# A change to a kernel

A Trainium2 kernel in Tile. Each change is traced through the code before it is run; then its result is given, and at the end why.

## The inputs

From the reference program:

~~~python
kernel_name = 'mk_adj_resnorm_d4_adj_64_d46c98'
~~~

The reference program's inputs, by name, type and shape:

~~~text
x: float32 [3327, 64]
adj: float32 [3327, 3327]
L0_gnn_W: float32 [64, 128]
L1_gnn_weight: float32 [64, 64]
L1_gnn_bias: float32 [64]
L2_gnn_W: float32 [128, 64]
L2_gnn_b: float32 [64]
L3_gnn_weight: float32 [64, 64]
L3_gnn_bias: float32 [64]
~~~

## The kernel

This version passes the check below. Parts that the changes do not touch are left out, as marked.

~~~python
from contextlib import ExitStack
import concourse.bass as bass
import concourse.tile as tile
from concourse import mybir
from concourse._compat import with_exitstack
from concourse.masks import make_identity
FP = mybir.dt.float32
BF = mybir.dt.bfloat16
I32 = mybir.dt.int32
U16 = mybir.dt.uint16
U8 = mybir.dt.uint8
AF = mybir.ActivationFunctionType
ALU = mybir.AluOpType
AX = mybir.AxisListType
PSUM = bass.MemoryType.PSUM
N = 3327
P = 128
NB = 26
NP = NB * P
D = 64
CH = 832
HC = CH // 2
NCH = NP // CH
ORDER = (0, 3, 1, 2)
GROUPS = {0: (0, 6), 3: (20, 26), 1: (6, 13), 2: (13, 20)}
ORDER2 = (2, 3, 1, 0)
GROUPS2 = {2: (13, 19), 3: (19, 26), 1: (7, 13), 0: (0, 7)}
GB = 7
PAIRS = [0, 1, 2, 3, 4, 5, 10, 11, 12, 6, 7, 8, 9]
EARLY = 9
LN_EPS = 1e-5
MIN_NORM = 1e-15
MAP_MIN = 1e-15
TANH_CLIP = 1.0 - 1e-5
N0 = 0.25
C1, C2, C3 = 0.666678, 0.39892487, 0.31451103
LN_SHIFT = 40
RSQRT_MAGIC = 1597463007.0
S_FAR = 60.0
F3 = -0.40563387
FD = -1.39663527
FB = 0.04357218
FG = 1.76325574
NEAR_SS = S_FAR * LN_EPS / (1.0 - S_FAR / D) if S_FAR < D else 1e30
MAX_NEIGH = 100
LATE_RANKS = 3
LATE_LAG = 2
# ... lines 48 to 56 left out
LATE_AT = 3
L3_ENGINES = "VSVVS"
BITS_AHEAD = 9
L3_FIRST = "VVSVSS"
L3_MADE = (6, 6, 7, 8, 9, 11, 13)
L3_LATER = 12
AHEAD3 = (4, 5)
L3_AMONG = {2: (1, 3, 5, 7, 9, 11, 12), 3: range(13)}
L3_LEFT = 16
L3_BESIDE = 12
LAST_PAIR = 3
# ... lines 68 to 82 left out
):
    nc = tc.nc
    const = ctx.enter_context(tc.tile_pool(name="const", bufs=1))
    nodes = ctx.enter_context(tc.tile_pool(name="nodes", bufs=1))
    small = ctx.enter_context(tc.tile_pool(name="small", bufs=2))
    adjp = ctx.enter_context(tc.tile_pool(name="adjp", bufs=4))
    yp = ctx.enter_context(tc.tile_pool(name="yp", bufs=2))
    w0 = const.tile([D, 2, D], FP, name="w0")
    nc.scalar.dma_start(out=w0, in_=w0t.rearrange("(t k) f -> k t f", t=2))
    ident = const.tile([P, P], FP, name="ident")
    make_identity(nc, ident)
    basis = const.tile([D, D], FP, name="basis")
# ... lines 95 to 101 left out
    def issue_after(ins, other):
        tc.add_manual_dep(
            ins.ins, other.ins.name,
            mybir.DependencyInfo(mybir.DependencyClass.NoSync, mybir.DependencyReason.DATA),
            reason="order",
        )
    def turn(t, dst, behind=None):
        m = const.tile([P, 2], FP, name="turn_m", bufs=2)[0 : t.shape[0], :]
        issued = nc.vector.tensor_reduce(m[:, 0:1], t, axis=AX.X, op=ALU.add)
        if behind is not None:
            issue_after(issued, behind)
        nc.vector.scalar_tensor_tensor(
            m[:, 1:2], m[:, 0:1], -0.125, t[:, 0:1], op0=ALU.mult, op1=ALU.add
        )
        nc.vector.tensor_scalar(m[:, 1:2], m[:, 1:2], 1.0 / 7, None, op0=ALU.mult)
        nc.vector.tensor_scalar(dst[:, 1:D], t[:, 1:D], m[:, 1:2], None, op0=ALU.add)
        return nc.vector.tensor_scalar(dst[:, 0:1], m[:, 0:1], 0.125, None, op0=ALU.mult)
    nc.vector.tensor_add(w0[:, 0, :], w0[:, 0, :], ident[0:D, 0:D])
    w0r = const.tile([D, 2, D], FP, name="w0r")
    for k in range(2):
        turned = turn(w0[:, k, :], w0r[:, k, :])
    w1s = const.tile([D, D], FP, name="w1s")
    w2s = const.tile([D, 2, D], FP, name="w2s")
    w3s = const.tile([D, D], FP, name="w3s")
    b2s = const.tile([1, D], FP, name="b2s")
    bias = {name: const.tile([P, 1, D], FP, name=f"bias_{name}") for name in ("b1", "b3")}
    def load_weights():
        nc.sync.dma_start(out=w1s, in_=w1)
        nc.sync.dma_start(out=w2s, in_=w2.rearrange("(t k) f -> k t f", t=2))
        nc.sync.dma_start(out=w3s, in_=w3)
        nc.sync.dma_start(out=b2s, in_=b2.partition_broadcast(1))
        nc.sync.dma_start(out=bias["b1"][:, 0, :], in_=b1.partition_broadcast(P))
        nc.sync.dma_start(out=bias["b3"][:, 0, :], in_=b3.partition_broadcast(P))
    sign = const.tile([P, 1], FP, name="sign")
# ... lines 136 to 138 left out
    exp_bias = const.tile([P, 1], FP, name="exp_bias")
    nc.gpsimd.memset(exp_bias, 0.5 * LN_SHIFT * 0.6931471805599453)
    ln_eps = const.tile([P, 1], FP, name="ln_eps")
    nc.gpsimd.memset(ln_eps, LN_EPS)
    far_bias = const.tile([P, 1], FP, name="far_bias")
    nc.gpsimd.memset(far_bias, FB - 0.5)
    tri = const.tile([P, P], BF, name="tri")
# ... lines 146 to 155 left out
    minus = const.tile([P, P], BF, name="minus")
    nc.gpsimd.memset(minus, -1.0)
    minus_last = const.tile([P, 1], FP, name="minus_last")
    last_bias = const.tile([P, 1], FP, name="last_bias")
# ... lines 160 to 165 left out
    nothing = const.tile([P, 1], FP, name="nothing")
    deg = const.tile([P, NB], FP, name="deg")
    ones = const.tile([P, 1], FP, name="ones")
    nc.gpsimd.memset(ones, 1.0)
    real = const.tile([P, NB], FP, name="real")
# ... lines 171 to 175 left out
    near = const.tile([P, NB], FP, name="near_nodes")
    n_near = const.tile([1, 1], I32, name="n_near")
    om = const.tile([P, NB], FP, name="om")
    scale1 = const.tile([P, NB], FP, name="scale1")
    scale2 = const.tile([P, NB], FP, name="scale2")
    w1r = const.tile([D, D], FP, name="w1r")
    wl1 = const.tile([P, D + 2], FP, name="wl1")
    wl2 = const.tile([P, 2 * D], FP, name="wl2")
    nc.gpsimd.memset(wl1, 0.0)
    nc.gpsimd.memset(wl2, 0.0)
    rank = nodes.tile([P, NCH - 1, NB, CH], U8, name="rank")
    xr = nodes.tile([P, NB, D], FP, name="xr")
    nc.gpsimd.memset(xr[:, :, 0:1], 0.0)
    sums = nodes.tile([P, NP], FP, name="sums")
    xu = nodes.tile([P, NB, D + 2], FP, name="xu")
    uw = nodes.tile([P, 2, NP], FP, name="uw")
    ut, wt = uw[:, 0, :], uw[:, 1, :]
    twice = nodes.tile([P, GB, 2, D], FP, name="twice")
    last_a = nodes.tile([P, CH], FP, name="last_a")
    last_more = nodes.tile([P, CH], U8, name="last_more")
    y_last = nodes.tile([P, GB, D], FP, name="y_last")
    ss_last = nodes.tile([P, GB], FP, name="ss_last")
# ... lines 198 to 200 left out
    def load_adj(c, jp, t=None):
        if isinstance(t, list):
            for k in range(2):
                nc.sync.dma_start(out=t[k], in_=adjt[c, 2 * jp + k])
            return t
        if t is None:
            t = adjp.tile([P, 2, CH], FP, name="adj", tag="adj")
        nc.sync.dma_start(out=t, in_=adjt[c, 2 * jp : 2 * jp + 2].rearrange("b p i -> p b i"))
        return t
    class Banks:
        def __init__(self, stack, name):
            self.pool = stack.enter_context(tc.tile_pool(name=name, bufs=1, space=PSUM))
            self.turns = [0, 1, 2]
        def pair(self, which=None):
            if which is None:
                which = self.turns.pop(0)
                self.turns.append(which)
            return self.pool.tile([P, 2, 512], FP, name=f"two{which}", tag=f"two{which}")
        def short(self):
            which = self.turns.pop(0)
            self.turns.insert(1, which)
            return self.pair(which)
        def one(self, which):
            return self.pool.tile([P, 512], FP, name=f"one{which}", tag=f"one{which}")
    def per_block(t, nb, width):
        if len(t.shape) == 3:
            t = t.rearrange("p t c -> p (t c)")
        return t[:, 0 : nb * width].rearrange("p (b f) -> p b f", f=width)
    def col(t, nb, width=D):
        return t[:, 0:nb].unsqueeze(2).to_broadcast([P, nb, width])
    def blocks_of(c, groups=GROUPS):
        return (*groups[c], groups[c][1] - groups[c][0])
    class Work:
        def __init__(self, nb, bank=None):
            self.nb, self.bank, self.tiles = nb, bank, {}
        def __call__(self, name):
            in_psum = ("root", "ss", "s", "a")
            if self.bank is None or name not in in_psum:
                if name not in self.tiles:
                    self.tiles[name] = small.tile([P, GB], FP, name=name, tag=name)
                return self.tiles[name][:, 0 : self.nb]
            k = GB * (D + in_psum.index(name))
            return self.bank[:, k : k + self.nb]
    def root_steps(v, work, result="root"):
        y, h = work("root"), work("part")
        r = y if result == "root" else work(result)
# ... lines 247 to 249 left out
        for step in range(3):
# ... lines 251 to 256 left out
            )
    def rsqrt(v, work, result="root"):
        y, h = work("root"), work("part")
        nc.vector.tensor_scalar(
            y.bitcast(I32), v.bitcast(I32), -0.5, RSQRT_MAGIC, op0=ALU.mult, op1=ALU.add
        )
        nc.vector.tensor_mul(h, v, y)
        nc.vector.tensor_mul(h, h, y)
        nc.vector.scalar_tensor_tensor(h, h, -10.0 / 3, h, op0=ALU.add, op1=ALU.mult)
        nc.vector.scalar_tensor_tensor(y, h, 5.0, y, op0=ALU.add, op1=ALU.mult)
        nc.vector.scalar_tensor_tensor(h, v, -27.0 / 1024, y, op0=ALU.mult, op1=ALU.mult)
        nc.vector.tensor_mul(h, h, y)
        r = y if result == "root" else work(result)
        nc.vector.scalar_tensor_tensor(r, h, 9.0 / 16, y, op0=ALU.add, op1=ALU.mult)
        return r
    def all_of(steps):
        while True:
            try:
                next(steps)
            except StopIteration as end:
                return end.value
    def step(steps, behind):
        issued = next(steps, None)
        if issued is None:
            return False
        if behind is not None:
            for ins in issued if isinstance(issued, list) else [issued]:
                issue_after(ins, behind)
        return True
    def sum_of_squares(y, nb, s, alone=False, sq=None, made=None):
        width = y.shape[2]
        if sq is None:
            sq = small.tile([P, GB, D], FP, name="sq", tag="sq", bufs=1)
        if alone:
            nc.vector.tensor_mul(sq[:, 0:nb, 0:width], y, y)
        else:
            squares = nc.scalar.activation(sq[:, 0:nb, 0:width], y, AF.Square)
            if made is not None:
                made.append(squares)
        return nc.vector.tensor_reduce(s, sq[:, 0:nb, 0:width], axis=AX.X, op=ALU.add)
    def variance(s, work):
        v = work("var")
        return v, nc.vector.tensor_scalar(v, s, 1.0 / D, LN_EPS, op0=ALU.mult, op1=ALU.add)
    def deviation(s, work):
        return rsqrt(variance(s, work)[0], work)
    def table_root(s, work, behind=None):
        y, h = work("root"), work("part")
        issued = nc.scalar.activation(y, s, AF.Abs_reciprocal_sqrt, bias=ln_eps, scale=1.0 / D)
        if behind is not None:
            issue_after(issued, behind)
        nc.vector.scalar_tensor_tensor(h, s, D * LN_EPS, y, op0=ALU.add, op1=ALU.mult)
        nc.vector.tensor_mul(h, h, y)
        nc.vector.scalar_tensor_tensor(y, h, -3.0 * D, y, op0=ALU.add, op1=ALU.mult)
        return y
    def table_norm(s, work):
        y, h = work("root"), work("part")
        nc.scalar.activation(y, s, AF.Abs_reciprocal_sqrt)
        nc.vector.tensor_mul(h, s, y)
        nc.vector.tensor_mul(h, h, y)
        nc.vector.scalar_tensor_tensor(h, h, -10.0 / 3, h, op0=ALU.add, op1=ALU.mult)
        nc.vector.scalar_tensor_tensor(y, h, 5.0, y, op0=ALU.add, op1=ALU.mult)
        return y
    def node_tile(name):
        return yp.tile([P, GB, D], FP, name=name, tag="y")
    def keep_sums(c, acc, row, both=False):
        for h in range(2):
            issued = (nc.vector.tensor_copy if both and h == 0 else nc.scalar.copy)(
                sums[row : row + D, bass.ds(c * CH + h * HC, HC)], acc[h * D : (h + 1) * D, 0:HC]
            )
            if h == 0:
                first = issued
        return first
    def halves(t):
        return t.rearrange("p (h c) -> p h c", h=2)
    def aggregate_pair(acc, x, a2, jp, first, last, behind=None):
        for k in (1, 0):
            a = a2[k] if isinstance(a2, list) else a2[:, k, :]
            for h in range(2):
                issued = nc.tensor.matmul(
                    acc[h * D : (h + 1) * D, 0:HC], lhsT=x[:, 2 * jp + k, 0:D],
                    rhs=a[:, bass.ts(h, HC)],
                    start=(first and k == 1), stop=(last and k == 0),
                )
                if behind is not None:
                    issue_after(issued, behind)
        return issued
    class Ranks:
        def __init__(self, rank, mp, masked):
            self.rank, self.mp, self.masked, self.after = rank, mp, masked, None
        def mask(self, jp, a2):
            mask = self.mp.tile([P, 2, CH], U16, name="mask", tag="m16").bitcast(BF)
            if isinstance(a2, list):
                for k, a in enumerate(a2):
                    issued = nc.vector.tensor_scalar(
                        mask[:, k, :], a, 0.0, None, op0=ALU.not_equal
                    )
            else:
                issued = nc.vector.tensor_scalar(mask, a2, 0.0, None, op0=ALU.not_equal)
            self.masked.append([self, jp, mask, False])
            carry(self.masked)
            return issued
    class Places:
        def __init__(self, banks):
            self.banks, self.turn = banks, 0
        def zero(self):
            t = self.free()
            self.turn = 2 - self.turn
            return t
        def one(self):
            return self.banks.pair(1)
        def free(self):
            return self.banks.pair(self.turn)
    def carry(masked):
        if not masked or masked[0][3]:
            return
        ranks, _, mask, _ = masked[0]
        masked[0][3] = True
        if ranks.after is not None:
            last = mask[P - 32 : P, 1, :]
            ranks.carried = nc.vector.scalar_tensor_tensor(
                halves(last), ranks.after[P - 32 : P, :, 0:HC], minus_last[P - 32 : P, :],
                halves(last), op0=ALU.mult, op1=ALU.add,
            )
    def count(masked, places, left=0, behind=None):
        issued = None
        while len(masked) > left:
# ... lines 383 to 415 left out
    def sums0(c, bank):
        b0, b1_, nb = blocks_of(c)
        last = c == ORDER[-1]
# ... lines 419 to 424 left out
        rd = small.tile([P, GB], FP, name="rd", tag="rd")
# ... lines 426 to 430 left out
        ss = ss_last[:, 0:nb] if last else Work(nb)("ss")
# ... lines 432 to 435 left out
        one, two = scale1[:, b0:b1_], scale2[:, b0:b1_]
# ... lines 437 to 440 left out
        return y, ss
    def features0(c, y, ss, work, aside=False):
        b0, b1_, nb = blocks_of(c)
        half, s, inverse, a = work("vn"), work("s"), work("var"), work("a")
# ... lines 445 to 473 left out
    def finish0(c, bank):
        y, ss = yield from sums0(c, bank)
        yield from features0(c, y, ss, Work(blocks_of(c)[2]), True)
    def transposes0(c, place, behind=None, aside=False, k0=0, k1=GB):
        b0, _, nb = blocks_of(c)
        k1 = min(k1, nb)
# ... lines 480 to 489 left out
    with ExitStack() as l0s:
        banks = Banks(l0s, "l0psum")
        l0 = l0s.enter_context(tc.tile_pool(name="l0", bufs=1))
        mp = l0s.enter_context(tc.tile_pool(name="l0m", bufs=L0_SPILL + 3))
        places = Places(banks)
        x0w = l0.tile([P, NB, D], FP, name="x0w")
# ... lines 496 to 509 left out
        def later_weights(behind):
            w1h = const.tile([D, D], FP, name="w1h")
            turn(w1s, w1h, behind)
            b1s = const.tile([P, D], FP, name="b1s")
# ... lines 514 to 533 left out
            for t in (w3s, bias["b3"][:, 0, :]):
                mean = const.tile([P, 1], FP, name="mean")[0 : t.shape[0], :]
# ... lines 536 to 538 left out
        def load_xt(cols):
            nc.sync.dma_start(out=ut[0:D, cols], in_=xt[:, cols])
# ... lines 541 to 545 left out
        masked, issued, counted, side = [], None, None, None
# ... lines 547 to 589 left out
        nearest = small.tile([P, 1], FP, name="nearest", tag="nearest")
# ... lines 591 to 594 left out
    def adj_pairs(there):
        for c in ORDER:
            for jp in PAIRS:
                yield c, jp, there.pop(0) if there else load_adj(c, jp)
    def finish1(c, y, work):
        in_steps = c != ORDER[-1]
        b0, b1_, nb = blocks_of(c)
        ss, v, vn = work("ss"), work("var"), work("vn")
# ... lines 603 to 614 left out
        v, _ = variance(ss, work)
# ... lines 616 to 619 left out
    def layer1_far(banks):
        with tc.tile_pool(name="l1w", bufs=1) as wp:
            def tile_p():
                return wp.tile([P, CH], FP, name="p", tag="p", bufs=4)
            def tile_s():
                return wp.tile([P, CH], FP, name="s", tag="s", bufs=L1_AHEAD + 3)
            def far_v(c, jb, after):
                v = banks.pair()
                for h in range(2):
                    rows = slice(h * D, (h + 1) * D)
                    issued = nc.tensor.matmul(
                        v[:, h, 0:HC], lhsT=wt[rows, bass.ts(jb, P)],
                        rhs=ut[rows, bass.ds(c * CH + h * HC, HC)], start=True, stop=True,
                    )
                    if after is not None:
                        issue_after(issued, after)
                return v[:, :, 0:HC], issued
            def far_factors(v, a, engine):
                p = tile_p()
                issued = nc.vector.scalar_tensor_tensor(
# ... lines 640 to 644 left out
                    def last():
                        return nc.vector.scalar_tensor_tensor(
                            halves(s), v, FG, halves(p), op0=ALU.add, op1=ALU.mult
                        )
# ... lines 649 to 653 left out
            def far_aggregate(jb, s, acc, first, last, after):
                for h in range(2):
                    issued = nc.tensor.matmul(
                        acc[h * D : (h + 1) * D, 0:HC], lhsT=xu[:, jb, 0:D],
                        rhs=s[:, bass.ts(h, HC)], start=first, stop=last,
                    )
                    if after is not None and h == 0:
                        issue_after(issued, after)
                return issued
            def keep1(c, acc):
                keep_sums(c, acc, D)
                last = c == ORDER[-1]
                for h in range(2) if last else range(1):
                    cols = bass.ds(c * CH + h * HC, HC) if last else bass.ts(c, CH)
                    (nc.vector if last else nc.gpsimd).tensor_mul(
                        sums[0:D, cols], sums[D : 2 * D, cols], ut[D : 2 * D, cols]
                    )
            def own1(c, bank, ks, after):
                b0, b1_, nb = blocks_of(c)
                for k in ks:
                    if k < nb:
                        issued = nc.tensor.matmul(
                            per_block(bank, nb, D)[:, k, :], lhsT=ut[0:D, bass.ts(b0 + k, P)],
                            rhs=w1r, start=True, stop=True,
                        )
                        issue_after(issued, after)
            def epilogue1(c, bank, which, after=None):
# ... lines 681 to 690 left out
                u = small.tile([P, GB], FP, name="u1", tag="u1")
# ... lines 692 to 694 left out
                z = wp.tile([P, GB, D], FP, name="z1", tag="z")[:, 0:nb, :]
# ... lines 696 to 710 left out
            pairs = adj_pairs(first_pairs)
            waiting, last, side, total, summed, kept = [], None, None, NCH * NB, None, {}
            for start in range(0, total + L1_AHEAD, L1_GROUP):
                group = range(start, start + L1_GROUP)
# ... lines 715 to 726 left out
                for i in group:
                    p_issued, next_last = None, None
                    if made:
# ... lines 730 to 732 left out
                        s, next_last, p_issued = far_factors(v, a, engine)
                        waiting.append((jb, s))
                    if last is not None:
                        issued = last()
# ... lines 737 to 761 left out
                for i in group:
# ... lines 763 to 765 left out
                    if j == 0:
                        acc = banks.one(n % 2)
                    summed = far_aggregate(*waiting.pop(0), acc, j == 0, j == NB - 1, v_issued)
                    if j == NB - 1:
                        keep1(ORDER[n], acc)
# ... lines 771 to 776 left out
    def layer1_near():
# ... lines 778 to 780 left out
        with tc.tile_pool(name="l1", bufs=1) as l1, tc.tile_pool(
            name="l1w", bufs=2
        ) as wp, tc.tile_pool(name="l1y", bufs=1) as yp, tc.tile_pool(
            name="l1pair", bufs=2, space=PSUM
        ) as pp, tc.tile_pool(name="l1acc", bufs=1, space=PSUM) as accp, tc.tile_pool(
            name="l1ep", bufs=2, space=PSUM
        ) as epp:
            xn = xu
            lden = l1.tile([D + 2, NP], FP, name="lden")
            rhs1, ld2 = ut[0 : D + 2, :], wt[0 : D + 2, :]
            for c in ORDER:
# ... lines 792 to 794 left out
                s = small.tile([P, GB], FP, name="s", tag="s")
# ... lines 796 to 800 left out
                xb = yp.tile([P, GB, D + 2], FP, name="xb", tag="m1")
# ... lines 802 to 804 left out
                for k0 in range(0, nb, 4):
                    kn = min(4, nb - k0)
                    cols = bass.ds((b0 + k0) * P, kn * P)
                    t1 = epp.tile([P, 512], FP, name="t1", tag="ep")
                    t2 = epp.tile([P, 512], FP, name="t2", tag="ep")
# ... lines 810 to 818 left out
            def pair_norms(c, jb, h):
                den = wp.tile([P, HC], FP, name="den", tag="den")
                d2 = wp.tile([P, HC], FP, name="d2", tag="d2")
                cols = bass.ds(c * CH + h * HC, HC)
                pd = pp.tile([P, 512], FP, name="pd", tag="pd")
                pn = pp.tile([P, 512], FP, name="pn", tag="pn")
# ... lines 825 to 832 left out
                p = wp.tile([P, HC], FP, name="p", tag="p")
                nc.gpsimd.tensor_mul(p, d2, den)
                q = wp.tile([P, HC], FP, name="q", tag="q")
                nc.scalar.activation(q, p, AF.Ln, scale=float(2.0**LN_SHIFT))
                return den, d2, p, q
            def pair_factors(den, d2, p, q):
                nc.scalar.activation(q, q, AF.Exp, bias=exp_bias, scale=-0.5)
                t = wp.tile([P, HC], FP, name="t", tag="t")
                nc.scalar.activation(t, q, AF.Square)
                nc.vector.tensor_mul(t, t, p)
                nc.vector.scalar_tensor_tensor(q, t, -3.0, q, op0=ALU.add, op1=ALU.mult)
                nc.vector.scalar_tensor_tensor(d2, d2, -0.5, q, op0=ALU.mult, op1=ALU.mult)
                nc.vector.tensor_scalar_min(den, d2, TANH_CLIP)
                return den, q, p, t
            def aggregate(jb, h, n, q, p, t, a, acc, first, last):
# ... lines 848 to 850 left out
                z = wp.tile([P, HC], FP, name="z", tag="z", bufs=1)
                nc.scalar.activation(z, n, AF.Square)
                s = wp.tile([P, HC], FP, name="s", tag="s")
# ... lines 854 to 857 left out
                near = wp.tile([P, HC], U8, name="near", tag="near")
# ... lines 859 to 865 left out
            def epilogue1(c):
# ... lines 867 to 870 left out
                pm = epp.tile([P, 512], FP, name="pm", tag="ep")
# ... lines 872 to 876 left out
                m = yp.tile([P, GB, D + 2], FP, name="m1", tag="m1")[:, 0:nb, :]
                nc.scalar.copy(m, pm)
                u = small.tile([P, GB], FP, name="u1", tag="u1")
                xm = small.tile([P, GB], FP, name="xm", tag="xm")
# ... lines 881 to 892 left out
                aggt = yp.tile([D, GB * P], FP, name="aggt", tag="xm")
                for k0 in range(0, nb, 4):
                    kn = min(4, nb - k0)
                    pt = epp.tile([P, 512], FP, name="pt", tag="ep")
# ... lines 897 to 899 left out
                pv = per_block(epp.tile([P, 512], FP, name="pv", tag="ep"), nb, D)
# ... lines 901 to 909 left out
            for c in ORDER:
                acc = accp.tile([P, 2, 512], FP, name="acc1", tag="acc")
# ... lines 912 to 931 left out
    def half_of(t, k):
        return t[:, bass.ts(k, 2 * CH)].rearrange("p (b i) -> p b i", b=2)
    def load_ahead2(more):
        def load(k, t):
            return load_adj(ORDER2[0], PAIRS[k], t)
        loaded = [load(k, half_of(*t)) for k, t in enumerate(((ut, 0), (wt, 0), (wt, 1)))]
        yield loaded
        places = [[more(2 * i + k) for k in range(2)] for i in range(4)]
        loaded += [load(3 + k, t) for k, t in enumerate((*places, half_of(ut, 1)))]
        yield
        loaded.append(load(8, half_of(ut, 0)))
    def begin2(banks, loading, loaded, behind):
        next(loading)
        acc = banks.pair(banks.turns[0])[:, 0, :]
        rows = last_rows([(c, rank[:, c]) for c in ORDER2 if c != LATE_RANKS])
        next(rows)
        for i in range(EARLY):
            aggregate_pair(acc, xr, loaded[i], PAIRS[i], i == 0, False, behind)
            if i == 0:
                all_of(loading)
        return acc, rows
    def layers_2_and_3(banks, acc, done, rows, there):
        with tc.tile_pool(name="l2m", bufs=10) as mp, tc.tile_pool(name="late", bufs=1) as late:
            parts = late.tile([P, NB, 3 * D], BF, name="parts")
            def prologue2(c, behind):
                b0, b1_, nb = blocks_of(c, GROUPS2)
                cols = bass.ds(b0 * P, nb * P)
                pt = banks.pair(2).rearrange("p t c -> p (t c)")
                for k in range(nb):
                    issued = nc.tensor.transpose(pt[0:D, bass.ts(k, P)], xr[:, b0 + k, :], ident)
                    issue_after(issued, behind)
                nc.scalar.copy(sums[0:D, cols], pt[0:D, 0 : nb * P])
                nc.gpsimd.memset(sums[0:1, cols], 1.0)
                x2 = twice[:, 0:nb, 0, :]
                m = small.tile([P, GB], FP, name="x2_m", tag="x2_m")
                xs = xr[:, b0:b1_, 1:D]
                issued = nc.vector.tensor_reduce(m[:, 0:nb], xs, axis=AX.X, op=ALU.add)
                if c == ORDER2[0]:
                    issue_after(issued, done)
                nc.vector.tensor_scalar(x2[:, :, 0], m[:, 0:nb], 0.125, None, op0=ALU.mult)
                nc.vector.tensor_scalar(m[:, 0:nb], m[:, 0:nb], -1.0 / 56, None, op0=ALU.mult)
                issued = nc.vector.tensor_tensor(x2[:, :, 1:D], xs, col(m, nb, D - 1), op=ALU.add)
                return x2, issued
            def epilogue2(c, x2, behind=None):
# ... lines 976 to 990 left out
                m = small.tile([P, GB], FP, name="ln_m", tag="ln_m")
# ... lines 992 to 994 left out
                aside.tensor_tensor(y, y, col(m, nb), op=ALU.subtract)
                nc.vector.tensor_scalar_max(ss, ss, 1e-24)
                r, k = (rsqrt(ss, work), 1.0) if alone else (table_norm(ss, work), 0.375)
                nc.vector.scalar_tensor_tensor(y, y, k, col(r, nb), op0=ALU.mult, op1=ALU.mult)
                aside.tensor_add(y, y, x2)
                ss = work("ss")
                summed.append(sum_of_squares(y, nb, ss, alone))
                r, k = (deviation(ss, work), 1.0) if alone else (table_root(ss, work), -0.5 / D)
                left = node_tile("left")
                copy = nc.vector.tensor_copy if alone else nc.scalar.copy
                for k0, k1 in ((0, 3), (3, nb)) if alone else ((0, nb),):
                    xs = x3[:, b0 + k0 : b0 + k1, :]
                    first = nc.vector.scalar_tensor_tensor(
                        xs, y[:, k0:k1, :], k, col(r[:, k0:k1], k1 - k0), op0=ALU.mult, op1=ALU.mult
                    )
                    if k0 > 0:
                        issue_after(first, issued)
                    hi, mid, lo = (parts[:, b0 + k0 : b0 + k1, bass.ts(i, D)] for i in range(3))
                    copy(hi, xs)
                    nc.vector.tensor_sub(left[:, k0:k1, :], xs, hi)
                    nc.vector.tensor_copy(mid, left[:, k0:k1, :])
                    issued = nc.vector.tensor_sub(lo, left[:, k0:k1, :], mid)
                xs = x3[:, b0:b1_, :]
                aside.tensor_tensor(
                    xs, xs, bias["b3"].to_broadcast([P, nb, D]), op=ALU.add
                )
                return issued
            acc3, begun, bits_of, bits_made, ranks_of = {}, set(), {}, [], {}
            summed = []
            def expand(behind=None):
                k = len(bits_made)
                if k >= len(pieces):
                    return False
                bits_made.append(k)
                c, jp = pieces[k]
                bits = mp.tile([P, 2, CH], U16, name="bits", tag="m16")
                src = last_rank if c == LATE_RANKS else rank[:, c]
                src = src[:, 2 * jp : 2 * jp + 2, :]
                bits_of[k] = bits
                engine = L3_FIRST[k] if k < len(L3_FIRST) else L3_ENGINES[k % len(L3_ENGINES)]
                if k in beside:
                    engine = "S"
                if engine == "S":
                    issued = nc.scalar.mul(bits, src, 128.0)
                else:
                    issued = nc.vector.tensor_scalar(bits, src, 128.0, None, op0=ALU.mult)
                if behind is not None:
                    issue_after(issued, behind[engine])
                    behind[engine] = issued
                elif engine == "V" and L3_LATER <= k < L3_LATER + BITS_AHEAD:
                    issue_after(issued, summed[1])
                return True
            def piece(k, behind=None):
                if not acc3:
                    for which in range(2):
                        two = banks.pair(which)
                        for half in range(2):
                            acc3[ORDER2[which + 2 * half]] = two[:, half, :]
                    last = {"V": ranks_of[LATE_RANKS].carried, "S": ranks_of[LATE_RANKS].made}
                    for _ in L3_FIRST:
                        expand(last)
                    step(late_rows, last["V"])
                    all_of(late_rows)
                while len(bits_made) < (L3_MADE[k] if k < len(L3_MADE) else k + BITS_AHEAD + 1):
                    if not expand():
                        break
                c, jp = pieces[k]
                bits, last = bits_of.pop(k), jp == LAST_PAIR
                for b in range(2):
                    for part in range(3):
                        for h in range(2):
                            issued = nc.tensor.matmul(
                                acc3[c][h * D : (h + 1) * D, 0:HC],
                                lhsT=parts[:, 2 * jp + b, bass.ts(part, D)],
                                rhs=bits[:, b, bass.ts(h, HC)].bitcast(BF),
                                start=(c not in begun and b == 0 and part == 0),
                                stop=(last and b == 1 and part == 2),
                            )
                            if behind is not None:
                                issue_after(issued, behind)
                begun.add(c)
                return issued
            def epilogue3(b0, b1_, bank, behind, made):
                nb = b1_ - b0
                pt = per_block(bank, nb, D)
                for k in range(nb):
                    issued = nc.tensor.matmul(
                        pt[:, k, :], lhsT=sums[0:D, bass.ts(b0 + k, P)], rhs=w3s,
                        start=True, stop=True,
                    )
                    if behind is not None:
                        issue_after(issued, behind)
                y = node_tile("y3")[:, 0:nb, :]
                nc.vector.scalar_tensor_tensor(
                    y, pt, float(2.0 ** (127 - MAX_NEIGH)), x3[:, b0:b1_, :],
                    op0=ALU.mult, op1=ALU.add,
                )
                work = Work(nb)
                ss = work("ss")
                o = adjp.tile([P, 2, CH], FP, name="o", tag="adj").rearrange("p t c -> p (t c)")
                o = o[:, 0 : 2 * GB * D].rearrange("p (b f) -> p b f", f=D)
                sum_of_squares(y, nb, ss, sq=o[:, GB : 2 * GB, :], made=made)
                yield
                r, o = table_root(ss, work, made[-1]), o[:, 0:nb, :]
                nc.vector.scalar_tensor_tensor(
                    o, y, -0.5 / D, col(r, nb), op0=ALU.mult, op1=ALU.mult
                )
                full = min(b1_, N // P)
                nc.sync.dma_start(
                    out=out[b0 * P : full * P, :].rearrange("(c p) d -> p c d", p=P),
                    in_=o[:, 0 : full - b0, :],
                )
                if full < b1_:
                    nc.sync.dma_start(out=out[full * P : N, :], in_=o[0 : N - full * P, nb - 1, :])
            pieces = [(c, jp) for jp in (7, 8, 9, 10, 11, 12, 4, 5, 6) for c in ORDER2]
            behind = sum(map(len, L3_AMONG.values()))
            pieces[0:behind] = sorted(pieces[0:behind], key=lambda piece: piece[0] == LATE_RANKS)
            pieces += [(c, jp) for c in ORDER2 for jp in (0, 1, 2, LAST_PAIR)]
            left3 = len(pieces) - 4 * NCH
            beside = range(left3 - L3_LEFT + BITS_AHEAD, left3 - L3_LEFT + BITS_AHEAD + L3_BESIDE)
            ahead = [half_of(wt, k) for k in range(2)] + [
                [mp.tile([P, CH], FP, name="a1", tag="m16") for _ in range(2)] for _ in range(2)
# ... lines 1117 to 1121 left out
            for n, c in enumerate(ORDER2):
# ... lines 1123 to 1131 left out
                for i, jp in enumerate(order):
# ... lines 1133 to 1143 left out
                    if ranks:
                        mask = ranks.mask(jp, a2)
                        for k3 in AHEAD3 if i == NB // 2 - 1 else ():
                            t = [mp.tile([P, CH], FP, name="a1", tag="m16") for _ in range(2)]
# ... lines 1148 to 1168 left out
            for n in range(NCH + 1):
                for i in range(4):
                    if n < NCH:
                        issued = piece(k)
                        k += 1
                    if n > 0 and i == (1 if n < NCH else 0):
                        b0, b1_, nb = blocks_of(ORDER2[n - 1], GROUPS2)
                        halves3 = ((b0, b0 + 3), (b0 + 3, b1_)) if n == NCH else ((b0, b1_),)
                        made, ends = [], []
                        for half, blocks in enumerate(halves3):
                            ends.append(epilogue3(
                                *blocks, banks.one((n + half) % 2), issued if n < NCH else None, made
# ... lines 1181 to 1184 left out
                if n < NCH:
                    keep_sums(ORDER2[n], acc3[ORDER2[n]], 0, True)
    some_near = nc.values_load(n_near[0:1, 0:1], min_val=0, max_val=NP)
    with tc.If(some_near == 0) as cmp:
        with ExitStack() as arm:
            banks = Banks(arm, "psum_far")
            layers_2_and_3(banks, *layer1_far(banks))
    with cmp.Else():
        done = layer1_near()
        with ExitStack() as arm:
            banks = Banks(arm, "psum_near")
            with tc.tile_pool(name="l2a_near", bufs=8) as more:
                loading = load_ahead2(lambda k: more.tile([P, CH], FP, name="ahead", tag="ahead"))
                acc, rows = begin2(banks, loading, next(loading), None)
            layers_2_and_3(banks, acc, done, rows, {})
def kernel(**inputs):
# ... lines 1201 to 1206 left out
    adj = _np.asarray(inputs["adj"])
# ... lines 1208 to 1225 left out
    for name, a in given.items():
        a = _np.ascontiguousarray(a)
        arrays[f"in_{name}_dram"] = a
        args.append(
            nc.dram_tensor(
# ... lines 1231 to 1233 left out
    args.append(nc.dram_tensor("out_0_dram", (N, D), FP, kind="ExternalOutput").ap())
# ... lines 1235 to 1239 left out
~~~

## The check

Each version is built for the chip and then run in the instruction-level simulator with its race detector on. The run must end, and the outputs must be finite and agree with the reference within bounds. A version can fail by a data race, a semaphore race, a deadlock, NaN or inf, wrong values, a read of memory that it has not written, or a refusal by the build. The simulator fills memory that was never written with NaN and refuses most reads of bytes that still belong to an earlier tile. Tile gives a tile its slot at its first write; tiles of one tag take their slots in the order in which the code first writes them, while other ready work may be reordered; a deadlock over slots is found when the kernel is built.

## Change 1, to the kernel above

~~~diff
--- before.py
+++ after.py
@@ -6,6 +6,7 @@
 from concourse.masks import make_identity
 FP = mybir.dt.float32
 BF = mybir.dt.bfloat16
+FR = mybir.dt.float32r
 I32 = mybir.dt.int32
 U16 = mybir.dt.uint16
 U8 = mybir.dt.uint8
@@ -43,6 +44,7 @@
 FG = 1.76325574
 NEAR_SS = S_FAR * LN_EPS / (1.0 - S_FAR / D) if S_FAR < D else 1e30
 MAX_NEIGH = 100
+LN2 = 0.6931471805599453
 LATE_RANKS = 3
 LATE_LAG = 2
 L0_SPILL = 6
@@ -55,16 +57,16 @@
 EPILOGUE1_AT = 7
 OWN2_AT = 10
 LATE_AT = 3
-L3_ENGINES = "VSVVS"
-BITS_AHEAD = 9
-L3_FIRST = "VVSVSS"
-L3_MADE = (6, 6, 7, 8, 9, 11, 13)
-L3_LATER = 12
+ORDER3 = (2, 1, 0, 3)
+EARLY3 = (7, 8, 9, 10, 11, 12, 4, 5, 6)
+LATE3 = (0, 1, 2, 3)
 AHEAD3 = (4, 5)
-L3_AMONG = {2: (1, 3, 5, 7, 9, 11, 12), 3: range(13)}
-L3_LEFT = 16
-L3_BESIDE = 12
-LAST_PAIR = 3
+L3_AMONG = {2: (1, 3, 5, 7, 9, 11, 12), 3: (2, 3, 4, 5, 6, 7, 8, 9, 10, 11)}
+L3_ENGINES = "SGSGSSGSGSSGSGSGSG" + "SGSGSG" + "SSSGSSSGSSSG" + "SG" * 8
+L3_FIRST = 2
+M16 = 9
+BITS_AHEAD = 2
+BITS_AHEAD_WIDE = 6
 @with_exitstack
 def four_gnn_layers_kernel(
     ctx: ExitStack,
@@ -122,13 +124,14 @@
         turned = turn(w0[:, k, :], w0r[:, k, :])
     w1s = const.tile([D, D], FP, name="w1s")
     w2s = const.tile([D, 2, D], FP, name="w2s")
-    w3s = const.tile([D, D], FP, name="w3s")
+    w3s = const.tile([P, D], FP, name="w3s")
     b2s = const.tile([1, D], FP, name="b2s")
     bias = {name: const.tile([P, 1, D], FP, name=f"bias_{name}") for name in ("b1", "b3")}
     def load_weights():
         nc.sync.dma_start(out=w1s, in_=w1)
         nc.sync.dma_start(out=w2s, in_=w2.rearrange("(t k) f -> k t f", t=2))
-        nc.sync.dma_start(out=w3s, in_=w3)
+        for h in range(2):
+            nc.sync.dma_start(out=w3s[h * D : (h + 1) * D, :], in_=w3)
         nc.sync.dma_start(out=b2s, in_=b2.partition_broadcast(1))
         nc.sync.dma_start(out=bias["b1"][:, 0, :], in_=b1.partition_broadcast(P))
         nc.sync.dma_start(out=bias["b3"][:, 0, :], in_=b3.partition_broadcast(P))
@@ -308,9 +311,20 @@
         nc.vector.tensor_mul(h, h, y)
         nc.vector.scalar_tensor_tensor(y, h, -3.0 * D, y, op0=ALU.add, op1=ALU.mult)
         return y
-    def table_norm(s, work):
+    def log_root(s, work, behind=None):
         y, h = work("root"), work("part")
-        nc.scalar.activation(y, s, AF.Abs_reciprocal_sqrt)
+        issued = nc.scalar.activation(h, s, AF.Ln, bias=ln_eps, scale=1.0 / D)
+        if behind is not None:
+            issue_after(issued, behind)
+        nc.scalar.activation(y, h, AF.Exp, scale=-0.5)
+        nc.vector.scalar_tensor_tensor(h, s, D * LN_EPS, y, op0=ALU.add, op1=ALU.mult)
+        nc.vector.tensor_mul(h, h, y)
+        nc.vector.scalar_tensor_tensor(y, h, -3.0 * D, y, op0=ALU.add, op1=ALU.mult)
+        return y
+    def log_norm(s, work):
+        y, h = work("root"), work("part")
+        nc.scalar.activation(h, s, AF.Ln)
+        nc.scalar.activation(y, h, AF.Exp, scale=-0.5)
         nc.vector.tensor_mul(h, s, y)
         nc.vector.tensor_mul(h, h, y)
         nc.vector.scalar_tensor_tensor(h, h, -10.0 / 3, h, op0=ALU.add, op1=ALU.mult)
@@ -951,8 +965,8 @@
                 all_of(loading)
         return acc, rows
     def layers_2_and_3(banks, acc, done, rows, there):
-        with tc.tile_pool(name="l2m", bufs=10) as mp, tc.tile_pool(name="late", bufs=1) as late:
-            parts = late.tile([P, NB, 3 * D], BF, name="parts")
+        with tc.tile_pool(name="l2m", bufs=M16) as mp, tc.tile_pool(name="late", bufs=1) as late:
+            parts = late.tile([P, NB, 2 * D], FR, name="parts")
             def prologue2(c, behind):
                 b0, b1_, nb = blocks_of(c, GROUPS2)
                 cols = bass.ds(b0 * P, nb * P)
@@ -994,13 +1008,12 @@
                 aside = nc.vector if alone else nc.gpsimd
                 aside.tensor_tensor(y, y, col(m, nb), op=ALU.subtract)
                 nc.vector.tensor_scalar_max(ss, ss, 1e-24)
-                r, k = (rsqrt(ss, work), 1.0) if alone else (table_norm(ss, work), 0.375)
+                r, k = (rsqrt(ss, work), 1.0) if alone else (log_norm(ss, work), 0.375)
                 nc.vector.scalar_tensor_tensor(y, y, k, col(r, nb), op0=ALU.mult, op1=ALU.mult)
                 aside.tensor_add(y, y, x2)
                 ss = work("ss")
                 summed.append(sum_of_squares(y, nb, ss, alone))
-                r, k = (deviation(ss, work), 1.0) if alone else (table_root(ss, work), -0.5 / D)
-                left = node_tile("left")
+                r, k = (deviation(ss, work), 1.0) if alone else (log_root(ss, work), -0.5 / D)
                 copy = nc.vector.tensor_copy if alone else nc.scalar.copy
                 for k0, k1 in ((0, 3), (3, nb)) if alone else ((0, nb),):
                     xs = x3[:, b0 + k0 : b0 + k1, :]
@@ -1009,77 +1022,110 @@
                     )
                     if k0 > 0:
                         issue_after(first, issued)
-                    hi, mid, lo = (parts[:, b0 + k0 : b0 + k1, bass.ts(i, D)] for i in range(3))
+                    hi, lo = (parts[:, b0 + k0 : b0 + k1, bass.ts(i, D)] for i in range(2))
                     copy(hi, xs)
-                    nc.vector.tensor_sub(left[:, k0:k1, :], xs, hi)
-                    nc.vector.tensor_copy(mid, left[:, k0:k1, :])
-                    issued = nc.vector.tensor_sub(lo, left[:, k0:k1, :], mid)
+                    issued = nc.vector.tensor_sub(lo, xs, hi.bitcast(FP))
                 xs = x3[:, b0:b1_, :]
                 aside.tensor_tensor(
                     xs, xs, bias["b3"].to_broadcast([P, nb, D]), op=ALU.add
                 )
                 return issued
-            acc3, begun, bits_of, bits_made, ranks_of = {}, set(), {}, [], {}
+            acc3, begun, bits_of, bits_made, ranks_of, issued3 = {}, set(), {}, [], {}, []
             summed = []
+            held = {"m16": [], "adj": []}
+            def free(tag, count):
+                owners, bufs = held[tag], {"m16": M16, "adj": 4}[tag]
+                turns = range(len(owners) - bufs, len(owners) - bufs + count)
+                return all(t < 0 or owners[t] < len(issued3) for t in turns)
+            def hold(tag, k):
+                held[tag].append(k)
             def expand(behind=None):
                 k = len(bits_made)
                 if k >= len(pieces):
                     return False
+                c, jp = pieces[k]
+                engine = L3_ENGINES[k]
+                whole = k >= wide and free("adj", 1)
+                narrow = (engine == "G") + 2 * (not whole)
+                if narrow and not free("m16", narrow):
+                    return False
                 bits_made.append(k)
-                c, jp = pieces[k]
-                bits = mp.tile([P, 2, CH], U16, name="bits", tag="m16")
                 src = last_rank if c == LATE_RANKS else rank[:, c]
                 src = src[:, 2 * jp : 2 * jp + 2, :]
-                bits_of[k] = bits
-                engine = L3_FIRST[k] if k < len(L3_FIRST) else L3_ENGINES[k % len(L3_ENGINES)]
-                if k in beside:
-                    engine = "S"
-                if engine == "S":
-                    issued = nc.scalar.mul(bits, src, 128.0)
+                if engine == "G":
+                    exponents = mp.tile([P, 2, CH], U16, name="exponents", tag="m16")
+                    hold("m16", k)
+                    issued = nc.vector.tensor_scalar(exponents, src, 128.0, None, op0=ALU.mult)
+                    if behind is not None:
+                        issue_after(issued, behind[engine])
+                        behind[engine] = issued
+                if whole:
+                    t = adjp.tile([P, 2, CH], FR, name="bits", tag="adj")
+                    hold("adj", k)
+                    made = [(t, slice(0, 2))]
+                    bits_of[k] = [t[:, b, :] for b in range(2)]
                 else:
-                    issued = nc.vector.tensor_scalar(bits, src, 128.0, None, op0=ALU.mult)
-                if behind is not None:
-                    issue_after(issued, behind[engine])
-                    behind[engine] = issued
-                elif engine == "V" and L3_LATER <= k < L3_LATER + BITS_AHEAD:
-                    issue_after(issued, summed[1])
+                    bits_of[k] = [mp.tile([P, CH], FR, name="bits", tag="m16") for _ in range(2)]
+                    hold("m16", k), hold("m16", k)
+                    made = [(t, b) for b, t in enumerate(bits_of[k])]
+                for t, b in made:
+                    if engine == "G":
+                        nc.gpsimd.tensor_copy(t, exponents[:, b, :].bitcast(BF))
+                    else:
+                        issued = nc.scalar.activation(
+                            t, src[:, b, :], AF.Exp, bias=-127.0 * LN2, scale=LN2
+                        )
+                        if behind is not None:
+                            issue_after(issued, behind[engine])
+                            behind[engine] = issued
                 return True
             def piece(k, behind=None):
                 if not acc3:
                     for which in range(2):
                         two = banks.pair(which)
-                        for half in range(2):
-                            acc3[ORDER2[which + 2 * half]] = two[:, half, :]
-                    last = {"V": ranks_of[LATE_RANKS].carried, "S": ranks_of[LATE_RANKS].made}
-                    for _ in L3_FIRST:
+                        acc3[ORDER3[which]] = [two[:, h, :] for h in range(2)]
+                    last = {"G": ranks_of[LATE_RANKS].carried, "S": ranks_of[LATE_RANKS].made}
+                    held["m16"] += [1] * 2 * len(AHEAD3)
+                    for _ in range(L3_FIRST):
                         expand(last)
-                    step(late_rows, last["V"])
+                    step(late_rows, last["G"])
                     all_of(late_rows)
-                while len(bits_made) < (L3_MADE[k] if k < len(L3_MADE) else k + BITS_AHEAD + 1):
+                while len(bits_made) < k + 1 + (BITS_AHEAD_WIDE if k >= wide else BITS_AHEAD):
                     if not expand():
                         break
                 c, jp = pieces[k]
-                bits, last = bits_of.pop(k), jp == LAST_PAIR
+                if c not in acc3:
+                    if c == ORDER3[2]:
+                        acc3[c] = [banks.one(h) for h in range(2)]
+                    else:
+                        two = banks.pair(2)
+                        acc3[c] = [two[:, h, :] for h in range(2)]
+                bits, last = bits_of.pop(k), jp == LATE3[-1]
                 for b in range(2):
-                    for part in range(3):
-                        for h in range(2):
-                            issued = nc.tensor.matmul(
-                                acc3[c][h * D : (h + 1) * D, 0:HC],
-                                lhsT=parts[:, 2 * jp + b, bass.ts(part, D)],
-                                rhs=bits[:, b, bass.ts(h, HC)].bitcast(BF),
-                                start=(c not in begun and b == 0 and part == 0),
-                                stop=(last and b == 1 and part == 2),
-                            )
-                            if behind is not None:
-                                issue_after(issued, behind)
+                    for h in range(2):
+                        issued = nc.tensor.matmul(
+                            acc3[c][h][:, 0:HC],
+                            lhsT=parts[:, 2 * jp + b, :],
+                            rhs=bits[b][:, bass.ts(h, HC)],
+                            start=(c not in begun and b == 0),
+                            stop=(last and b == 1),
+                        )
+                        if behind is not None:
+                            issue_after(issued, behind)
                 begun.add(c)
+                issued3.append(k)
                 return issued
+            def keep_sums3(c):
+                for h in range(2):
+                    (nc.scalar.copy if h else nc.vector.tensor_copy)(
+                        sums[:, bass.ds(c * CH + h * HC, HC)], acc3[c][h][:, 0:HC]
+                    )
             def epilogue3(b0, b1_, bank, behind, made):
                 nb = b1_ - b0
                 pt = per_block(bank, nb, D)
                 for k in range(nb):
                     issued = nc.tensor.matmul(
-                        pt[:, k, :], lhsT=sums[0:D, bass.ts(b0 + k, P)], rhs=w3s,
+                        pt[:, k, :], lhsT=sums[:, bass.ts(b0 + k, P)], rhs=w3s,
                         start=True, stop=True,
                     )
                     if behind is not None:
@@ -1091,11 +1137,12 @@
                 )
                 work = Work(nb)
                 ss = work("ss")
+                held["adj"].append(-1)
                 o = adjp.tile([P, 2, CH], FP, name="o", tag="adj").rearrange("p t c -> p (t c)")
                 o = o[:, 0 : 2 * GB * D].rearrange("p (b f) -> p b f", f=D)
                 sum_of_squares(y, nb, ss, sq=o[:, GB : 2 * GB, :], made=made)
                 yield
-                r, o = table_root(ss, work, made[-1]), o[:, 0:nb, :]
+                r, o = log_root(ss, work, made[-1]), o[:, 0:nb, :]
                 nc.vector.scalar_tensor_tensor(
                     o, y, -0.5 / D, col(r, nb), op0=ALU.mult, op1=ALU.mult
                 )
@@ -1106,12 +1153,11 @@
                 )
                 if full < b1_:
                     nc.sync.dma_start(out=out[full * P : N, :], in_=o[0 : N - full * P, nb - 1, :])
-            pieces = [(c, jp) for jp in (7, 8, 9, 10, 11, 12, 4, 5, 6) for c in ORDER2]
-            behind = sum(map(len, L3_AMONG.values()))
-            pieces[0:behind] = sorted(pieces[0:behind], key=lambda piece: piece[0] == LATE_RANKS)
-            pieces += [(c, jp) for c in ORDER2 for jp in (0, 1, 2, LAST_PAIR)]
-            left3 = len(pieces) - 4 * NCH
-            beside = range(left3 - L3_LEFT + BITS_AHEAD, left3 - L3_LEFT + BITS_AHEAD + L3_BESIDE)
+            early, wide = ORDER3[0:2], sum(map(len, L3_AMONG.values()))
+            pieces = [(c, jp) for jp in EARLY3 for c in early]
+            pieces += [(c, jp) for c in ORDER3[2:] for jp in EARLY3]
+            left3 = len(pieces)
+            pieces += [(c, jp) for c in ORDER3 for jp in LATE3]
             ahead = [half_of(wt, k) for k in range(2)] + [
                 [mp.tile([P, CH], FP, name="a1", tag="m16") for _ in range(2)] for _ in range(2)
             ]
@@ -1167,23 +1213,24 @@
                 piece(k)
                 k += 1
             for n in range(NCH + 1):
-                for i in range(4):
+                for i in range(len(LATE3)):
                     if n < NCH:
                         issued = piece(k)
                         k += 1
                     if n > 0 and i == (1 if n < NCH else 0):
-                        b0, b1_, nb = blocks_of(ORDER2[n - 1], GROUPS2)
+                        c = ORDER3[n - 1]
+                        b0, b1_, nb = blocks_of(c, GROUPS2)
                         halves3 = ((b0, b0 + 3), (b0 + 3, b1_)) if n == NCH else ((b0, b1_),)
                         made, ends = [], []
                         for half, blocks in enumerate(halves3):
                             ends.append(epilogue3(
-                                *blocks, banks.one((n + half) % 2), issued if n < NCH else None, made
+                                *blocks, acc3[c][half], issued if n < NCH else None, made
                             ))
                             next(ends[-1])
                         for end in ends:
                             all_of(end)
                 if n < NCH:
-                    keep_sums(ORDER2[n], acc3[ORDER2[n]], 0, True)
+                    keep_sums3(ORDER3[n])
     some_near = nc.values_load(n_near[0:1, 0:1], min_val=0, max_val=NP)
     with tc.If(some_near == 0) as cmp:
         with ExitStack() as arm:
~~~

### Trace

1. Hunks in order.
- `FR` and `LN2` are added.
- The layer-3 constants are replaced: `ORDER3`, `EARLY3`, `LATE3`, a shorter `L3_AMONG[3]`, `M16 = 9`.
- `w3s` grows to `[P, D]` and takes two DMAs.
- `log_root` and `log_norm` use Ln then Exp.
- Pool `l2m` goes from 10 to 9 slots. `parts` becomes `[P, NB, 2*D]` in FR.
- `epilogue2` writes `hi` and `lo` only; `left` is removed.
- `expand` has `free`/`hold` bookkeeping on tags `m16` and `adj`. Bits are FR, made by ScalarE Exp or a GpSimd copy.
- `piece` uses two banks per chunk: `two0`, `two1`, `one0`+`one1`, `two2`.
- `keep_sums3` and `epilogue3` use all 128 rows of `sums`.
- The order of pieces changes, and `epilogue3` reuses `acc3[c][half]`.

2. SBUF space. `parts` goes from 26·192·2 = 9984 to 26·128·4 = 13312 bytes, which is +3328. One `m16` slot of 3328 bytes is removed. An FR tile `[P, CH]` is 832·4 = 3328 bytes and fits an `m16` slot. An FR tile `[P, 2, CH]` is 6656 bytes, equal to an `adj` slot. `w3s` stays at 256 bytes per partition. The net change is zero.

3. Index counts. Pieces number 18 + 18 + 16 = 52. `L3_ENGINES` has 18 + 6 + 12 + 16 = 52 letters. `wide` = 7 + 10 = 17. Can `bits_of.pop(k)` miss? Pieces 0 and 1 are made by the `L3_FIRST` loop. For a later unmade k, every owner is at most k−1 and `len(issued3)` is k, so `free` is true and `expand` makes it before the pop.

4. Slots of `m16`, first trips. `held` starts as [1,1,1,1] for the four `AHEAD3` tiles.
- k=0 (S) takes 2 slots and k=1 (G) takes 3, for 9 in all.
- At pieces 0 and 1, k=2 is refused (`1 < 0`, `1 < 1`).
- At piece 2 (i=5) k=2, 3 and 4 are traced, 7 tiles in all.
Do the `a1` tiles, booked as free after piece 1, cause a cycle? Piece 2 needs only its own two tiles, and 4 + 2 ≤ 9 once pieces 0 and 1 release theirs. The `a1` tiles are read by layer-2 aggregation, which reads no bits itself and, of the pieces, is queued behind 0 and 1 only. Later tiles only wait, so no cycle forms.

5. Slots of `adj`. Piece 15 expands up to k=17 and piece 16 up to k=18, and both are `whole`. They hold two of four slots while the last layer-2 loads may still be pending, which leaves two slots turning. From piece 17 on, `free("adj", 1)` caps bits at four, and the rest fall back to `m16`. The tile `o` is allocated without a `free` test. It can wait for bits tiles traced before it. Those are released by pieces whose own bits come earlier in k, and no such piece reads `o`. The wait therefore ends.

6. Who writes `parts` before a piece reads it? GROUPS2 assigns blocks 13–18 to chunk 2, 19–25 to chunk 3, 7–12 to chunk 1 and 0–6 to chunk 0.
- Piece 4 (jp=9, blocks 18 and 19) falls at i=9 of key 2 and needs chunk 3's `epilogue2`.
- Piece 12 (jp=4, blocks 8 and 9) falls at i=7 of key 3 and needs chunk 1's `epilogue2`. That read has moved earlier, from piece 24.
- jp 0–3 come after `left3`.
The line that calls `epilogue2` is among those left out.

7. PSUM. Chunks 2 and 1 take `two0` and `two1` at the first piece, which are the tags taken there before. Piece 18 takes `one0` and `one1`, and piece 27 takes `two2`. All 8 banks are then held until the late pieces. Does anything printed allocate PSUM after that? `epilogue3` now receives `acc3[c][half]`, and `Work(nb)` has no bank, so nothing printed does. The last `epilogue2` call relative to piece 18 is left out.

8. Accumulation flags. Each (c, h) owns a whole bank. `start=(c not in begun and b == 0)` fires once per bank, and the write covers all 128 partitions (lhsT is 128 × 128, N = 416). The Trainium skill, "PSUM — Partial Sum Buffer", says a first matmul clears the written-bits over its bank and quadrants only, so h=1's start leaves h=0 alone. The `start=True, stop=True` matmuls of `epilogue3` overwrite at most 7·64 = 448 columns after `keep_sums3(c)` has been traced as a reader, and Tile orders that pair. In `keep_sums3` VectorE and ScalarE read different banks.

9. Columns for `epilogue3` in ORDER3.
- c=2 reads columns 1664–2432, inside chunk 2 (1664–2496).
- c=1 reads 896–1664, inside chunk 1.
- c=0 reads 0–896 and needs chunks 0 and 1, both kept by then.
- c=3 reads 2432–3328 and needs chunks 2 and 3, both kept.
Rows 0–63 hold the `hi` sums and rows 64–127 the `lo` sums. Both halves of `w3s` are loaded with `w3`, so the contraction gives (hi + lo)·w3. The visible `mean` tile is sliced `[0 : t.shape[0], :]` and follows the new height.

10. Values of the bits. The old bits were rank·128 read as bf16, which is 2^(rank−127). The G path keeps this exactly and widens it. The S path computes exp(rank·ln2 − 127·ln2), the same value with a relative error of order 1e-5. Rank 0 gives 2^−127 in place of 0, which after the factor 2^27 is 2^−100 and negligible. A rank of 255 would already have been inf before the change.

11. Log roots. `ss` is clamped at 1e-24, so Ln is about −55.3 and Exp(27.6) is 1e12, both finite. `log_root` has argument s/D + `ln_eps` ≥ 1e-5. The refinement lines and the constants 0.375 and −0.5/D match those of `table_root` and `table_norm`. In both functions `h` is written by Ln before Exp reads it.

12. Legality. The GpSimd copies touch SBUF only and read the partitions they write. No DMA has an FR destination. `hi`, `lo` and the bits are all written under FR before the matmul, and `hi.bitcast(FP)` has the same element width. The line `bias=-127.0 * LN2` is a float, while every other printed nonzero bias is a `[P, 1]` tile. The Trainium skill, "ScalarE: Activation LUTs", states that bias may be an immediate, so the hardware allows it. On which engines may write float32r the Trainium skill does not say. This stays an open risk of refusal, with no printed rule broken.

13. Removed waits. `issue_after(issued, summed[1])` was an ordering hint without data, and the `beside` steering only chose the engine. `step(late_rows, last["G"])` keeps its anchor on the VectorE queue.

14. Weighing. No fault is certain from the printed lines. The possible ones rank in this order. First, a build refusal over the float bias or an FR output. Second, a slot cycle around `one0`/`one1` if an unseen allocation follows piece 18. Third, the earlier read of `parts` at piece 12. The riskiest printed access is the reuse of `acc3[c][half]` by `epilogue3`, closed by `keep_sums3(ORDER3[n])` being traced one trip earlier. The forecast is a pass, with modest confidence.

Verdict before the run: it passes the check (chance of passing: 52 in 100).

### Result

The version passed the check.

## Why change 1 passed

A near version deadlocked:

~~~text
DeadlockException: Deadlock detected!
Tile two2_4131 (needed by I-4133, InstMatmult from kernel.py::1091) is waiting for a slot of tag 'two2' (without tag= or offset=, a tile's tag is its name) of pool 'psum_far' (bufs=1); all of that tag's slots are held by two2_4130.
Tile bits_4176 (needed by I-4178, InstTensorCopy from kernel.py::1059) is waiting for a slot of tag 'm16' of pool 'l2m' (bufs=9); all of that tag's slots are held by bits_4086, bits_4087, bits_4114, bits_4115, bits_4144, bits_4145, bits_4160, bits_4161, exponents_4174.
[cut]
~~~

From that version to this one (the hunks that bear on the fault; 5 others are left out):

~~~diff
--- before.py
+++ after.py
@@ -1072,18 +1086,19 @@
                         acc3[ORDER3[which]] = [two[:, h, :] for h in range(2)]
                     last = {"G": ranks_of[LATE_RANKS].carried, "S": ranks_of[LATE_RANKS].made}
+                    held["m16"] += [1] * 2 * len(AHEAD3)
                     for _ in range(L3_FIRST):
                         expand(last)
                     step(late_rows, last["G"])
                     all_of(late_rows)
-                while len(bits_made) < L3_MADE.get(
-                    k, k + 1 + (BITS_AHEAD_WIDE if k >= wide else BITS_AHEAD)
-                ):
+                while len(bits_made) < k + 1 + (BITS_AHEAD_WIDE if k >= wide else BITS_AHEAD):
                     if not expand():
                         break
                 c, jp = pieces[k]
                 if c not in acc3:
-                    acc3[c] = [banks.one(h) for h in range(2)] if c == ORDER3[2] else [
-                        banks.pair(2)[:, h, :] for h in range(2)
-                    ]
+                    if c == ORDER3[2]:
+                        acc3[c] = [banks.one(h) for h in range(2)]
+                    else:
+                        two = banks.pair(2)
+                        acc3[c] = [two[:, h, :] for h in range(2)]
                 bits, last = bits_of.pop(k), jp == LATE3[-1]
                 for b in range(2):
~~~

The tightest resource is PSUM. From piece 27 all 8 banks hold layer-3 sums: `two0`, `two1`, `two2`, `one0` and `one1`, one slot per tag (`bufs=1`). Chunk 3 must fit both halves in one `two2` tile. The line `two = banks.pair(2)`, called once and then sliced by `two[:, h, :]`, ensures that.

The near version has `banks.pair(2)[:, h, :] for h in range(2)`. Each call to `pair` makes a new tile, so one slot must serve two tiles. The message names them: two2_4131 waits for the slot held by two2_4130. The rule comes from the code and the message: a tag with one slot holds one live tile, and the next waits until every access to the first is done.

The first tile is freed only after the h=0 matmuls of all 13 pieces of chunk 3 (27 to 35, 48 to 51) and its readers. Each bits tile of chunk 3 is also read by an h=1 matmul, which needs two2_4131, so those bits stay held. Nine `m16` slots and four `adj` slots cannot hold bits for 13 pieces. This likely explains the second printed wait, bits_4176 on tag `m16`. No run is shown with only the `pair(2)` line corrected; the same hunk also adds the `held["m16"]` line and drops `L3_MADE`. The simulator pass is no proof of the accuracy of Exp, Ln or float32r on the chip.

The trace in hindsight. Step 7 decided the forecast: it counted 8 banks held and no printed allocation after piece 27. It did not check that `banks.pair(2)` is called once, the call that makes the `two2` tiles named in the near version's message. Step 14 named the reuse of `acc3[c][half]` as the riskiest access instead.

Steps 4, 6 and 7 rested on left-out lines: the `i` at which pieces fall, the readers of the `a1` tiles, and the place of the `epilogue2` calls. The pass settles the three doubts of step 14 for the build and the simulator: the float bias and FR outputs are accepted, no cycle forms on `one0`/`one1`, and `parts` is written before piece 12.

To carry over. When an accumulator is split into per-half views, check whether the allocating call sits inside the comprehension: count the live tiles of each `bufs=1` tag. Then follow which other tiles cannot be released until the waiting one gets its slot.
